# A change to a kernel

A Trainium2 kernel in Tile. Each change is traced through the code before it is run; then its result is given, and at the end why.

## The inputs

From the reference program:

~~~python
kernel_name = 'mk_prb_d1_jaxref_r4_c800f6'
_drawn_inputs = setup_inputs
def setup_inputs(seed: int=0):
    np.random.seed(seed)
    _w = jnp.asarray
    def _L0_attn_setup():
        import jax, jax.numpy as jnp
        import numpy as np
        B, S, D = (2, 512, 256)
        N_HEADS, N_KV_HEADS = (16, 4)
        HEAD_DIM = D // N_HEADS
        KV_GROUPS = N_HEADS // N_KV_HEADS
        ROPE_BASE = 10000.0
        def _apply_rope(t, cos, sin):
            t1, t2 = jnp.split(t, 2, axis=-1)
            return jnp.concatenate([t1 * cos - t2 * sin, t1 * sin + t2 * cos], axis=-1)
        key = jax.random.key(seed)
        ks = jax.random.split(key, 5)
        s = 0.02
        return {'x': jax.random.normal(ks[0], (B, S, D), dtype=jnp.float32), 'wq': jax.random.normal(ks[1], (D, D), dtype=jnp.float32) * s, 'wk': jax.random.normal(ks[2], (D, N_KV_HEADS * HEAD_DIM), dtype=jnp.float32) * s, 'wv': jax.random.normal(ks[3], (D, N_KV_HEADS * HEAD_DIM), dtype=jnp.float32) * s, 'wo': jax.random.normal(ks[4], (D, D), dtype=jnp.float32) * s}
    _L0_attn_in = _L0_attn_setup()
    def _L0_ffn_setup():
        import jax, jax.numpy as jnp
        import numpy as np
        B, N, D = (4, 512, 256)
        SPARSITY = 0.01
        key = jax.random.key(seed)
        k1, k2, k3 = jax.random.split(key, 3)
        x = jax.random.normal(k1, (B, N, D), dtype=jnp.float32)
        spatial = jax.random.normal(k2, (D, D), dtype=jnp.float32) * 0.02
        freq = jnp.fft.fft(spatial, axis=-1)
        k = int(D * SPARSITY)
        mag = jnp.abs(freq)
        kth = jax.lax.top_k(mag, k)[0][:, -1:]
        w_sparse = jnp.where(mag >= kth, freq, 0.0 + 0j)
        bias = jax.random.normal(k3, (D,), dtype=jnp.float32) * 0.01
        return {'x': x, 'w_freq_real': jnp.real(w_sparse).astype(jnp.float32), 'w_freq_imag': jnp.imag(w_sparse).astype(jnp.float32), 'bias': bias}
    _L0_ffn_in = _L0_ffn_setup()
    _d = {'L0_attn_x': _L0_attn_in['x'], 'L0_attn_wq': _L0_attn_in['wq'], 'L0_attn_wk': _L0_attn_in['wk'], 'L0_attn_wv': _L0_attn_in['wv'], 'L0_attn_wo': _L0_attn_in['wo'], 'L0_ffn_w_freq_real': _L0_ffn_in['w_freq_real'], 'L0_ffn_w_freq_imag': _L0_ffn_in['w_freq_imag'], 'L0_ffn_bias': _L0_ffn_in['bias']}
    _x0 = _d['L0_attn_x']
    _d['L0_attn_x'] = jax.random.normal(jax.random.fold_in(jax.random.key(seed), 1), (2, 2048, 256), dtype=_x0.dtype)
    del _x0
    return _d
def setup_inputs(seed=0):
    import zlib
    import numpy as np
    out = dict(_drawn_inputs(seed))
    spreads = {}
    factors = {'L0_attn_wq': 8.0,
     'L0_attn_wk': 8.0,
     'L0_attn_wv': 8.0,
     'L0_attn_wo': 8.0,
     'L0_ffn_bias': 27.383}
    for name, (base, spread) in spreads.items():
        noise = np.random.default_rng([zlib.crc32(name.encode()), seed]).standard_normal(out[name].shape)
        drawn = base * np.exp(spread * noise) if base else spread * noise
        out[name] = jnp.asarray(drawn.astype(out[name].dtype))
    for name, factor in factors.items():
        out[name] = (out[name] * factor).astype(out[name].dtype)
    return out
~~~

## The kernel

This version passes the check below.

~~~python
from contextlib import ExitStack
import numpy as np
import concourse.bass as bass
import concourse.tile as tile
from concourse import mybir
from concourse.masks import make_identity
from concourse._compat import with_exitstack
F32 = mybir.dt.float32
BF16 = mybir.dt.bfloat16
AF = mybir.ActivationFunctionType
ALU = mybir.AluOpType
AX = mybir.AxisListType
PSUM = bass.MemoryType.PSUM
P = 128
EPS = 1e-5
NEG = -1e30
@with_exitstack
def tile_attn_plus_spectral_ffn(
    ctx: ExitStack,
    tc: tile.TileContext,
    x: bass.AP,
    wq: bass.AP,
    wk: bass.AP,
    wv: bass.AP,
    wo: bass.AP,
    w_re: bass.AP,
    w_im: bass.AP,
    bias: bass.AP,
    rope: bass.AP,
    dft: bass.AP,
    out: bass.AP,
):
    nc = tc.nc
    _, S, D = x.shape
    B = x.shape[0]
    DH = 16
    HALF = DH // 2
    NKV = wk.shape[1] // DH
    NH = D // DH
    NG = NH // NKV
    KVD = NKV * DH
    QD = 32
    SB = 512
    NI = SB // P
    NJ = S // SB
    NK = D // P
    SCALE = DH ** -0.5
    NC = NK + 1
    HP = P // 2
    QPART = "hhmhmlm"
    KPART = "hmhlmhl"
    KC = DH * len(QPART)
    KA = KC + 3
    blocks = [(b, j) for j in range(NJ) for b in range(B)]
    NB = len(blocks)
    at_block = {bj: n for n, bj in enumerate(blocks)}
    const = ctx.enter_context(tc.tile_pool(name="const", bufs=1))
    work = ctx.enter_context(tc.tile_pool(name="work", bufs=1))
    ps_st = ctx.enter_context(tc.tile_pool(name="ps_st", bufs=3, space=PSUM))
    ps_s = ctx.enter_context(tc.tile_pool(name="ps_s", bufs=2, space=PSUM))
    ps_av = ctx.enter_context(tc.tile_pool(name="ps_av", bufs=1, space=PSUM))
    def pair_bank(name, dt=F32):
        return ps_s.tile([P, 2, SB * 4 // mybir.dt.size(dt)], dt, tag="s", name=name)
    order = ctx.enter_context(tc.manual_schedule())
    def block_rows(n):
        b, j = blocks[n]
        return x[b, j * SB : (j + 1) * SB, :].rearrange("(i p) d -> p i d", p=P)
    xt = {}
    def load_x(n):
        xt[n] = work.tile([P, NI, D], F32, tag="xt", bufs=2, name=f"xt{n}")
        nc.sync.dma_start(out=xt[n], in_=block_rows(n))
    load_x(0)
    wk_sb = const.tile([P, NK, KVD], F32, name="wk_sb")
    nc.scalar.dma_start(out=wk_sb, in_=wk.rearrange("(c p) n -> p c n", p=P))
    wq_sb = const.tile([P, NK, D], F32, name="wq_sb")
    nc.scalar.dma_start(out=wq_sb, in_=wq.rearrange("(c p) n -> p c n", p=P))
    trig = const.tile([P, S // P, 3, HALF], F32, name="trig")
    nc.sync.dma_start(out=trig, in_=rope.rearrange("p (t k d) -> p t k d", k=3, d=HALF))
    wv_sb = const.tile([P, NK, KVD], F32, name="wv_sb")
    nc.scalar.dma_start(out=wv_sb, in_=wv.rearrange("(c p) n -> p c n", p=P))
    load_x(1)
    ident = const.tile([P, P], F32, name="ident")
    make_identity(nc, ident)
    neg_half = const.tile([P, NI], F32, name="neg_half")
    nc.gpsimd.memset(neg_half, -0.5)
    spec = {}
    for name, src, tag, bufs in (
        ("wre", w_re, "att", 2), ("dc", dft[0], "att", 2),
        ("wim", w_im, "attT", 1), ("ds", dft[1], "avs", 2),
    ):
        spec[name] = work.tile([P, NK, D], F32, tag=tag, bufs=bufs, name=name)
        nc.gpsimd.dma_start(out=spec[name], in_=src.rearrange("(c p) n -> p c n", p=P))
    wo_sb = const.tile([P, NK, D], F32, name="wo_sb")
    nc.gpsimd.dma_start(out=wo_sb, in_=wo.rearrange("(c p) n -> p c n", p=P))
    bias_sb = const.tile([P, D], F32, name="bias_sb")
    nc.gpsimd.dma_start(out=bias_sb, in_=bias.partition_broadcast(P))
    ident_h = const.tile([P, P], BF16, name="ident_h")
    nc.vector.tensor_copy(ident_h, ident)
    masks = []
    for name, sign in (("mask", 1), ("mask_t", -1)):
        m = const.tile([P, P], BF16, tag=name, name=name)
        nc.gpsimd.memset(m, 0.0)
        nc.gpsimd.affine_select(
            out=m, in_=m, pattern=[[-sign, P]], compare_op=ALU.is_ge, fill=NEG, base=0,
            channel_multiplier=sign,
        )
        masks.append(m)
    mask, mask_t = masks
    rstd, shift = {}, {}
    def row_stats(n):
        mv = work.tile([P, NI, 2], F32, tag="mv", bufs=2, name=f"mv{n}")
        for i in range(NI):
            st = work.tile([P, 6], F32, tag="bn", bufs=3, name=f"bn{n}_{i}")
            nc.vector.bn_stats(st, xt[n][:, i, :])
            nc.vector.bn_aggr(mv[:, i, :], st)
        rstd[n] = work.tile([P, NI], F32, tag="rs", bufs=2, name=f"rs{n}")
        nc.gpsimd.tensor_scalar(rstd[n], mv[:, :, 1], EPS, None, ALU.add)
        nc.gpsimd.tensor_tensor(rstd[n], rstd[n], neg_half, ALU.pow)
        shift[n] = work.tile([P, NI], F32, tag="sh", bufs=2, name=f"sh{n}")
        nc.vector.scalar_tensor_tensor(
            shift[n], mv[:, :, 0], -1.0, rstd[n], ALU.mult, ALU.mult
        )
    wp = const.tile([P, NK, NC, P], F32, name="wp")
    def order_weights():
        for f in range(2):
            cols = slice(f * HP, (f + 1) * HP)
            nc.scalar.copy(
                wp[:, :, NK, cols].rearrange("p k (e h) -> p k e h", h=NKV),
                wk_sb.rearrange("p k (h e) -> p k e h", h=NKV),
            )
        for f in range(2):
            cols = slice(f * HP, (f + 1) * HP)
            for k in range(NK):
                nc.scalar.copy(
                    wp[:, k, 0:NK, cols].rearrange("p c (e h) -> p c e h", h=NKV),
                    wq_sb[:, k, :].rearrange("p (c f h e) -> p f c e h", c=NK, f=2, h=NKV)[:, f],
                )
    cs = const.tile([P, NJ, 2, SB], F32, name="cs")
    def rotary_table(j):
        ex = []
        def expand():
            for a in range(2):
                ex.append(work.tile([P, NI, P], F32, tag="raw", bufs=3, name=f"trx{j}_{a}"))
            for f in range(2):
                for a, e, k in ((0, 0, 0), (0, 1, 0), (1, 0, 2), (1, 1, 1)):
                    at = f * HP + e * QD
                    nc.vector.tensor_copy(
                        ex[a][:, :, at : at + QD].rearrange("p i (d h) -> p i d h", h=NKV),
                        trig[:, j * NI : (j + 1) * NI, k, :]
                        .unsqueeze(3)
                        .to_broadcast([P, NI, HALF, NKV]),
                    )
        def turn():
            ps = pair_bank(f"ps_tr{j}")
            for i in range(NI):
                for a in range(2):
                    nc.tensor.transpose(ps[:, a, i * P : (i + 1) * P], ex[a][:, i, :], ident)
            nc.scalar.copy(cs[:, j, :, :], ps)
        return expand, turn
    mff = const.tile([P, NK, D], F32, name="mff")
    def spectral_matrix():
        wre, wim, dc, ds_ = (spec[k] for k in ("wre", "wim", "dc", "ds"))
        neg_s = work.tile([P, NK, D], F32, tag="xr", bufs=3, name="neg_s")
        at_ = work.tile([P, NK, D], F32, tag="xr", bufs=3, name="at_")
        et_ = work.tile([P, NK, D], F32, tag="xr", bufs=3, name="et_")
        nc.gpsimd.tensor_scalar(neg_s, ds_, -1.0, None, ALU.mult)
        pieces = []
        def left(o, dst, parts):
            cols = slice(o * P, (o + 1) * P)
            ps = pair_bank(f"ps_ff{o}")[:, 0, :D]
            for a, (w, f) in enumerate(parts):
                for c in range(NK):
                    nc.tensor.matmul(
                        ps, w[:, c, cols], f[:, c, :],
                        start=(a == 0 and c == 0), stop=(a == 1 and c == NK - 1),
                    )
            nc.scalar.mul(dst[:, o, :], ps, 1.0 / D)
        def right(r):
            cols = slice(r * P, (r + 1) * P)
            ps = pair_bank(f"ps_mff{r}")[:, 0, :D]
            for a, (w, f) in enumerate(((at_, dc), (et_, neg_s))):
                for c in range(NK):
                    nc.tensor.matmul(
                        ps, w[:, c, cols], f[:, c, :],
                        start=(a == 0 and c == 0), stop=(a == 1 and c == NK - 1),
                    )
            nc.scalar.copy(mff[:, r, :], ps)
        for o in range(NK):
            pieces.append(lambda o=o: left(o, at_, ((wre, dc), (wim, ds_))))
            pieces.append(lambda o=o: left(o, et_, ((wim, dc), (wre, neg_s))))
        for r in range(NK):
            pieces.append(lambda r=r: right(r))
        return pieces
    xnT, va, kst, qst = {}, {}, {}, {}
    def project(n):
        b, j = blocks[n]
        eng = nc.vector if n == 0 else nc.gpsimd
        raw, sw, part = {}, {}, {}
        def norm():
            for i in range(NI):
                eng.tensor_scalar(
                    xt[n][:, i, :], xt[n][:, i, :], rstd[n][:, i : i + 1], shift[n][:, i : i + 1],
                    ALU.mult, ALU.add,
                )
            va[n] = const.tile([P, NI, NKV, QD], F32, tag=f"va{n}", name=f"va{n}")
            nc.gpsimd.memset(va[n], 1.0)
            kst[n] = const.tile([P, NKV, SB], BF16, tag=f"kst{n}", name=f"kst{n}")
            nc.gpsimd.memset(kst[n][96:P, :, :], 1.0)
        def transpose_x():
            xnT[n] = work.tile([P, NK, SB], F32, tag="xnT", bufs=3, name=f"xnT{n}")
            ps = pair_bank(f"ps_x{n}")
            for c in range(NK):
                for i in range(NI):
                    nc.tensor.transpose(
                        ps[:, c, i * P : (i + 1) * P], xt[n][:, i, c * P : (c + 1) * P], ident
                    )
            if n == 0:
                nc.scalar.copy(xnT[n][:, 0, :], ps[:, 0, :])
                nc.vector.tensor_copy(xnT[n][:, 1, :], ps[:, 1, :])
            else:
                nc.scalar.copy(xnT[n], ps)
        def features(c):
            ps = pair_bank(f"ps_q{n}_{c}")[:, 0, :]
            for k in range(NK):
                nc.tensor.matmul(
                    ps, wp[:, k, c, :], xnT[n][:, k, :], start=(k == 0), stop=(k == NK - 1)
                )
            raw[c] = work.tile([P, SB], F32, tag="raw", bufs=3, name=f"raw{n}_{c}")
            nc.scalar.copy(raw[c], ps)
            sw[c] = work.tile([P, SB], F32, tag="sw", bufs=3, name=f"sw{n}_{c}")
            for at in range(0, P, HP):
                one, two = slice(at, at + QD), slice(at + QD, at + HP)
                nc.sync.dma_start(out=sw[c][one, :], in_=raw[c][two, :])
                nc.sync.dma_start(out=sw[c][two, :], in_=raw[c][one, :])
        def proj_v():
            ps = pair_bank(f"ps_v{n}")[:, 0, :]
            pv = ps[:, : NI * KVD].rearrange("p (i n) -> p i n", i=NI)
            for i in range(NI):
                for k in range(NK):
                    nc.tensor.matmul(
                        pv[:, i, :], xnT[n][:, k, i * P : (i + 1) * P], wv_sb[:, k, :],
                        start=(k == 0), stop=(k == NK - 1),
                    )
            nc.scalar.copy(va[n][:, :, :, 0:DH], pv.rearrange("p i (h d) -> p i h d", d=DH))
        def queue(f):
            if n == 0:
                return (nc.scalar, nc.gpsimd)[f] if f is not None else nc.sync
            return nc.sync
        def stack(c, a_part):
            src = part[c][:, "hml".index(a_part), :]
            for a in range(len(QPART)):
                rows = slice(a * DH, (a + 1) * DH)
                if c == NK:
                    if KPART[a] == a_part:
                        queue(None).dma_start(out=kst[n][rows, :, :], in_=src[0:HP, :])
                elif QPART[a] == a_part:
                    for f in range(2):
                        q = queue(f if c == 0 else None)
                        q.dma_start(
                            out=qst[n, 2 * c + f][rows, :, :], in_=src[f * HP : (f + 1) * HP, :]
                        )
        def rotate(c):
            ra = work.tile([P, SB], F32, tag="ra", bufs=1, name=f"ra{n}_{c}")
            eng.tensor_tensor(ra, raw[c], cs[:, j, 0, :], ALU.mult)
            eng.tensor_tensor(sw[c], sw[c], cs[:, j, 1, :], ALU.mult)
            eng.tensor_tensor(raw[c], ra, sw[c], ALU.add)
        def split(c):
            if c < NK:
                for g in (2 * c, 2 * c + 1):
                    qst[n, g] = work.tile([P, NKV, SB], BF16, tag="qst", bufs=8, name=f"qst{n}_{g}")
            part[c] = work.tile([P, 3, SB], BF16, tag="part", bufs=3, name=f"part{n}_{c}")
            ra = work.tile([P, SB], F32, tag="ra", bufs=1, name=f"rb{n}_{c}")
            eng.tensor_copy(part[c][:, 0, :], raw[c])
            stack(c, "h")
            eng.tensor_tensor(ra, raw[c], part[c][:, 0, :], ALU.subtract)
            eng.tensor_copy(part[c][:, 1, :], ra)
            stack(c, "m")
            eng.tensor_tensor(part[c][:, 2, :], ra, part[c][:, 1, :], ALU.subtract)
            stack(c, "l")
        return {
            "norm": norm, "x": transpose_x, "v": proj_v,
            **{f"proj{c}": (lambda c=c: features(c)) for c in range(NC)},
            **{f"rot{c}": (lambda c=c: rotate(c)) for c in range(NC)},
            **{f"split{c}": (lambda c=c: split(c)) for c in range(NC)},
        }
    units = [(n, g) for n in range(NB) for g in range(NG)]
    def maxima(n, g):
        b, j = blocks[n]
        t = {}
        slots = []
        def row_max(i, k, pr):
            if "mx" not in t:
                t["mx"] = work.tile([P, NI, NKV, NJ], F32, tag="mx", bufs=3, name=f"mx{n}_{g}")
            wd = SB if k < j else (i + 1) * P
            ps = pair_bank(f"sm{n}_{g}_{i}_{k}_{pr}")
            for e in range(2):
                h = 2 * pr + e
                nc.tensor.matmul(
                    ps[:, e, :wd],
                    qst[n, g][0:KC, h, i * P : (i + 1) * P],
                    kst[at_block[b, k]][0:KC, h, :wd],
                    start=True, stop=(k < j),
                )
                if k == j:
                    nc.tensor.matmul(
                        ps[:, e, wd - P : wd], ident_h, mask, start=False, stop=True
                    )
            nc.vector.tensor_reduce(
                t["mx"][:, i, 2 * pr : 2 * pr + 2, k], ps[:, :, :wd], AX.X, ALU.max
            )
        def parts():
            nm = work.tile([P, NI, NKV], F32, tag="nm", bufs=2, name=f"nm{n}_{g}")
            nc.vector.tensor_reduce(
                nm, t["mx"][:, :, :, : j + 1], AX.X, ALU.max, negate=True
            )
            t["np"] = work.tile([P, NI, 3, NKV], BF16, tag="np", bufs=2, name=f"np{n}_{g}")
            nc.vector.tensor_copy(t["np"][:, :, 0, :], nm)
            nc.vector.tensor_tensor(nm, nm, t["np"][:, :, 0, :], ALU.subtract)
            nc.vector.tensor_copy(t["np"][:, :, 1, :], nm)
            nc.vector.tensor_tensor(t["np"][:, :, 2, :], nm, t["np"][:, :, 1, :], ALU.subtract)
        def spread():
            ps = pair_bank(f"ps_m{n}_{g}", BF16)
            for i in range(NI):
                nc.tensor.transpose(
                    ps[0 : 3 * NKV, 0, i * P : (i + 1) * P],
                    t["np"][:, i, :, :].rearrange("p a h -> p (a h)"),
                    ident_h,
                )
            mt = work.tile([3 * NKV, SB], BF16, tag="mt", bufs=2, name=f"mt{n}_{g}")
            nc.scalar.copy(mt, ps[0 : 3 * NKV, 0, :SB])
            nc.scalar.dma_start(out=qst[n, g][KC:KA, :, :], in_=mt)
        for i in range(NI):
            for k in range(j + 1):
                for pr in range(NKV // 2):
                    slots.append(lambda i=i, k=k, pr=pr: row_max(i, k, pr))
        return slots, parts, spread
    es, av = {}, {}
    def scores(u, t, pr):
        n, g = units[u]
        b, j = blocks[n]
        kb = kst[at_block[b, t // NI]]
        kc = (t % NI) * P
        lo = max(0, t - j * NI) * P
        es[u, t, pr] = work.tile([P, 2, SB], F32, tag="es", bufs=6, name=f"es{u}_{t}_{pr}")
        for e in range(2):
            h = 2 * pr + e
            ps = ps_st.tile([P, SB], F32, tag="st", name=f"st{u}_{t}_{h}")
            nc.tensor.matmul(
                ps[:, lo:], kb[0:KA, h, kc : kc + P], qst[n, g][0:KA, h, lo:],
                start=True, stop=(t < j * NI),
            )
            if t >= j * NI:
                nc.tensor.matmul(ps[:, lo : lo + P], ident_h, mask_t, start=False, stop=True)
            nc.scalar.activation(es[u, t, pr][:, e, lo:], ps[:, lo:], AF.Exp, scale=SCALE)
    def values(u, t):
        n, g = units[u]
        b, j = blocks[n]
        nt = (j + 1) * NI
        if t == 0:
            av[u] = ps_av.tile([P, SB], F32, tag="av", name=f"av{u}")
        lo = max(0, t - j * NI) * P
        for h in range(NKV):
            nc.tensor.matmul(
                av[u][QD * h : QD * (h + 1), lo:],
                va[at_block[b, t // NI]][:, t % NI, h, :],
                es[u, t, h // 2][:, h % 2, lo:],
                start=(t == 0), stop=(t == nt - 1),
            )
    att, attT, avs = {}, {}, {}
    def take(u):
        avs[u] = work.tile([P, SB], F32, tag="avs", bufs=2, name=f"avs{u}")
        nc.scalar.copy(avs[u], av[u])
    def divide(u):
        n, g = units[u]
        if g == 0:
            att[n] = work.tile([P, NI, NG, NKV, DH], F32, tag="att", bufs=2, name=f"att{n}")
        ps = pair_bank(f"ps_a{u}")[:, 0, :].rearrange("p (i h e) -> p i h e", i=NI, h=NKV)
        for i in range(NI):
            nc.tensor.transpose(
                ps[:, i, :, :].rearrange("p h e -> p (h e)"), avs[u][:, i * P : (i + 1) * P], ident
            )
        rc = work.tile([P, NI, NKV], F32, tag="rc", bufs=2, name=f"rc{u}")
        nc.vector.reciprocal(rc, ps[:, :, :, DH])
        nc.vector.tensor_tensor(
            att[n][:, :, g], ps[:, :, :, 0:DH],
            rc.unsqueeze(3).to_broadcast([P, NI, NKV, DH]), ALU.mult,
        )
    def turn_back(n, c):
        if c == 0:
            attT[n] = work.tile([P, NK, SB], F32, tag="attT", bufs=1, name=f"attT{n}")
        ps = pair_bank(f"ps_t{n}_{c}")[:, 0, :]
        for i in range(NI):
            nc.tensor.transpose(
                ps[:, i * P : (i + 1) * P],
                att[n][:, i, 2 * c : 2 * c + 2].rearrange("p g h e -> p (g h e)"), ident,
            )
        nc.scalar.copy(attT[n][:, c, :], ps)
    xr = {}
    def residual(n, r):
        b, j = blocks[n]
        xr[n, r] = work.tile([P, 2, D], F32, tag="xr", bufs=3, name=f"xr{n}_{r}")
        at = j * SB + 2 * r * P
        nc.sync.dma_start(
            out=xr[n, r], in_=x[b, at : at + 2 * P, :].rearrange("(i p) d -> p i d", p=P)
        )
        nc.gpsimd.tensor_tensor(
            xr[n, r], xr[n, r], bias_sb.unsqueeze(1).to_broadcast([P, 2, D]), ALU.add
        )
    def output(n, i):
        b, j = blocks[n]
        r, e = divmod(i, 2)
        po = pair_bank(f"po{n}_{i}")[:, 0, :D]
        cols = slice(i * P, (i + 1) * P)
        pairs = [(xnT[n][:, c, cols], mff[:, c, :]) for c in range(NK)]
        pairs += [(attT[n][:, c, cols], wo_sb[:, c, :]) for c in range(NK)]
        for a, (lhs, rhs) in enumerate(pairs):
            nc.tensor.matmul(po, lhs, rhs, start=(a == 0), stop=(a == len(pairs) - 1))
        nc.vector.tensor_tensor(xr[n, r][:, e, :], po, xr[n, r][:, e, :], ALU.add)
        if e == 1:
            at = j * SB + 2 * r * P
            nc.sync.dma_start(
                out=out[b, at : at + 2 * P, :].rearrange("(i p) d -> p i d", p=P), in_=xr[n, r]
            )
    LEAD = 1.3
    LAG = 2
    steps = [(u, t) for u, (n, g) in enumerate(units) for t in range((blocks[n][1] + 1) * NI)]
    first = {}
    for at, (u, t) in enumerate(steps):
        first.setdefault(u, at)
    first[len(units)] = len(steps)
    todo = {}
    def when(at, what):
        todo.setdefault(at, []).append(what)
    def step_at(units_done):
        u = min(max(units_done, 0.0), float(len(units)))
        k = min(int(u), len(units) - 1)
        return first[k] + (u - k) * (first[k + 1] - first[k])
    made = [maxima(n, g) for n, g in units]
    a_list, a_upto = [], [0]
    for u, (slots, parts, spread) in enumerate(made):
        for k, s in enumerate(slots):
            a_list.append(s)
            if u and k == 1:
                a_list.append(made[u - 1][2])
        a_list.append(parts)
        a_upto.append(len(a_list))
    a_list.append(made[-1][2])
    a_upto[-1] = len(a_list)
    def a_target(units_done):
        u = min(units_done, float(len(units)))
        k = min(int(u), len(units) - 1)
        return int(a_upto[k] + (u - k) * (a_upto[k + 1] - a_upto[k]))
    p = [project(n) for n in range(NB)]
    def run(n, *names):
        for name in names:
            p[n][name]()
    done = 0
    def run_a(upto):
        nonlocal done
        while done < upto:
            a_list[done]()
            done += 1
    K, Q0, Q1 = NK, 0, 1
    row_stats(0)
    order_weights()
    run(0, "norm")
    expand, turn = rotary_table(0)
    expand()
    run(0, "x", f"proj{K}")
    turn()
    run(0, f"proj{Q0}")
    row_stats(1)
    run(1, "norm")
    run(0, f"rot{K}", f"split{K}", f"proj{Q1}", f"rot{Q0}", f"split{Q0}", "v")
    run(0, f"rot{Q1}", f"split{Q1}")
    load_x(2)
    fill = [p[1][name] for name in ("x", f"proj{K}", f"proj{Q0}", f"proj{Q1}", "v")]
    fill.append(lambda: run(1, *[f"{w}{c}" for c in (K, Q0, Q1) for w in ("rot", "split")]))
    fill += spectral_matrix()
    fill.pop(0)()
    fill.pop(0)()
    first_a = a_target(LEAD)
    for k in range(first_a):
        run_a(k + 1)
        if k % 2 and fill:
            fill.pop(0)()
    for what in fill:
        what()
    PLAN = (
        (16, "stats"), (15, "norm"), (12, "x"), (11, f"proj{K}"), (10, f"proj{Q0}"),
        (10, f"rot{K}"), (10, f"split{K}"), (9, f"proj{Q1}"), (8, "v"), (8, f"rot{Q0}"),
        (7, f"split{Q0}"), (5, f"rot{Q1}"), (4, f"split{Q1}"),
    )
    for n in range(2, NB):
        at = int(step_at(NG * n - LEAD - 0.2))
        p[n]["stats"] = lambda n=n: row_stats(n)
        if n > 2:
            when(max(0, at - 22), lambda n=n: load_x(n))
        if n % B == 0:
            expand, turn = rotary_table(n // B)
            when(at - 18, expand)
            when(at - 15, turn)
        for ahead, name in PLAN:
            when(at - ahead, p[n][name])
    for u, (n, g) in enumerate(units):
        end = first[u + 1]
        when(end + LAG - 1, lambda u=u: take(u))
        when(end + LAG, lambda u=u: divide(u))
        if g % 2:
            when(end + LAG + 2, lambda n=n, c=g // 2: turn_back(n, c))
        if g == NG - 1:
            for r in range(NI // 2):
                when(end + LAG - 4 + r, lambda n=n, r=r: residual(n, r))
            for i in range(NI):
                when(end + LAG + 3 + i, lambda n=n, i=i: output(n, i))
    last = max(max(todo), len(steps) + LAG)
    for at in range(last + 1):
        if at < len(steps):
            u, t = steps[at]
            frac = u + (t + 1) / (first[u + 1] - first[u])
            upto = a_target(frac + LEAD)
            scores(u, t, 0)
        if 0 <= at - LAG < len(steps):
            values(*steps[at - LAG])
        if at < len(steps):
            scores(u, t, 1)
            run_a(upto)
        for what in todo.get(at, []):
            what()
_INS = [
    "L0_attn_x", "L0_attn_wq", "L0_attn_wk", "L0_attn_wv", "L0_attn_wo",
    "L0_ffn_w_freq_real", "L0_ffn_w_freq_imag", "L0_ffn_bias",
]
def _rope_table(s, half):
    freq = np.float32(1.0) / np.float32(10000.0) ** (
        np.arange(half, dtype=np.float32) / np.float32(half)
    )
    ang = (np.arange(s, dtype=np.float32)[:, None] * freq[None, :]).astype(np.float64)
    t = np.stack([np.cos(ang), np.sin(ang), -np.sin(ang)], axis=1).astype(np.float32)
    return np.ascontiguousarray(t.reshape(s // P, P, 3 * half).transpose(1, 0, 2)).reshape(P, -1)
def _dft_table(d):
    k = np.outer(np.arange(d), np.arange(d)) % d
    ang = 2.0 * np.pi * k / d
    return np.stack([np.cos(ang), np.sin(ang)]).astype(np.float32)
def kernel(**inputs):
    import concourse.bacc as _bacc
    from concourse.bass_utils import run_bass_kernel_spmd as _run
    nc = _bacc.Bacc("TRN2", target_bir_lowering=False, num_devices=1)
    arrays, args = {}, []
    def give(name, a):
        a = np.ascontiguousarray(a)
        arrays[name] = a
        args.append(nc.dram_tensor(name, a.shape, mybir.dt.from_np(a.dtype), kind="ExternalInput").ap())
    for name in _INS:
        give(f"in_{name}_dram", inputs[name])
    b, s, d = inputs["L0_attn_x"].shape
    give("rope_dram", _rope_table(s, 8))
    give("dft_dram", _dft_table(d))
    args.append(nc.dram_tensor("out_0_dram", (b, s, d), F32, kind="ExternalOutput").ap())
    with tile.TileContext(nc) as tc:
        tile_attn_plus_spectral_ffn(tc, *args)
    r = _run(nc, [arrays], core_ids=[0])
    return r.results[0]["out_0_dram"]
~~~

## The check

Each version is built for the chip and then run in the instruction-level simulator with its race detector on. The run must end, and the outputs must be finite and agree with the reference within bounds. A version can fail by a data race, a semaphore race, a deadlock, NaN or inf, wrong values, a read of memory that it has not written, or a refusal by the build. The simulator fills memory that was never written with NaN and refuses most reads of bytes that still belong to an earlier tile. Tile gives a tile its slot at its first write; tiles of one tag take their slots in the order in which the code first writes them, while other ready work may be reordered; a deadlock over slots is found when the kernel is built.

## Change 1, to the kernel above

~~~diff
--- before.py
+++ after.py
@@ -59,8 +59,8 @@
     ps_st = ctx.enter_context(tc.tile_pool(name="ps_st", bufs=3, space=PSUM))
     ps_s = ctx.enter_context(tc.tile_pool(name="ps_s", bufs=2, space=PSUM))
     ps_av = ctx.enter_context(tc.tile_pool(name="ps_av", bufs=1, space=PSUM))
-    def pair_bank(name, dt=F32):
-        return ps_s.tile([P, 2, SB * 4 // mybir.dt.size(dt)], dt, tag="s", name=name)
+    def bank(name, dt=F32):
+        return ps_st.tile([P, SB * 4 // mybir.dt.size(dt)], dt, tag="st", name=name)
     order = ctx.enter_context(tc.manual_schedule())
     def block_rows(n):
         b, j = blocks[n]
@@ -96,16 +96,18 @@
     nc.gpsimd.dma_start(out=bias_sb, in_=bias.partition_broadcast(P))
     ident_h = const.tile([P, P], BF16, name="ident_h")
     nc.vector.tensor_copy(ident_h, ident)
-    masks = []
-    for name, sign in (("mask", 1), ("mask_t", -1)):
-        m = const.tile([P, P], BF16, tag=name, name=name)
-        nc.gpsimd.memset(m, 0.0)
-        nc.gpsimd.affine_select(
-            out=m, in_=m, pattern=[[-sign, P]], compare_op=ALU.is_ge, fill=NEG, base=0,
-            channel_multiplier=sign,
+    mask = const.tile([P, P], BF16, name="mask")
+    nc.gpsimd.memset(mask, 0.0)
+    nc.gpsimd.affine_select(
+        out=mask, in_=mask, pattern=[[-1, P]], compare_op=ALU.is_ge, fill=NEG, base=0,
+        channel_multiplier=1,
+    )
+    swap = const.tile([P, P], F32, name="swap")
+    for e in range(2):
+        nc.vector.tensor_copy(
+            swap.rearrange("p (a e q) -> p a e q", e=2, q=QD)[:, :, e, :],
+            ident.rearrange("p (a e q) -> p a e q", e=2, q=QD)[:, :, 1 - e, :],
         )
-        masks.append(m)
-    mask, mask_t = masks
     rstd, shift = {}, {}
     def row_stats(n):
         mv = work.tile([P, NI, 2], F32, tag="mv", bufs=2, name=f"mv{n}")
@@ -151,11 +153,11 @@
                         .to_broadcast([P, NI, HALF, NKV]),
                     )
         def turn():
-            ps = pair_bank(f"ps_tr{j}")
-            for i in range(NI):
-                for a in range(2):
-                    nc.tensor.transpose(ps[:, a, i * P : (i + 1) * P], ex[a][:, i, :], ident)
-            nc.scalar.copy(cs[:, j, :, :], ps)
+            for a in range(2):
+                ps = bank(f"ps_tr{j}_{a}")
+                for i in range(NI):
+                    nc.tensor.transpose(ps[:, i * P : (i + 1) * P], ex[a][:, i, :], ident)
+                nc.scalar.copy(cs[:, j, a, :], ps)
         return expand, turn
     mff = const.tile([P, NK, D], F32, name="mff")
     def spectral_matrix():
@@ -167,7 +169,7 @@
         pieces = []
         def left(o, dst, parts):
             cols = slice(o * P, (o + 1) * P)
-            ps = pair_bank(f"ps_ff{o}")[:, 0, :D]
+            ps = bank(f"ps_ff{o}")[:, :D]
             for a, (w, f) in enumerate(parts):
                 for c in range(NK):
                     nc.tensor.matmul(
@@ -177,7 +179,7 @@
             nc.scalar.mul(dst[:, o, :], ps, 1.0 / D)
         def right(r):
             cols = slice(r * P, (r + 1) * P)
-            ps = pair_bank(f"ps_mff{r}")[:, 0, :D]
+            ps = bank(f"ps_mff{r}")[:, :D]
             for a, (w, f) in enumerate(((at_, dc), (et_, neg_s))):
                 for c in range(NK):
                     nc.tensor.matmul(
@@ -195,45 +197,53 @@
     def project(n):
         b, j = blocks[n]
         eng = nc.vector if n == 0 else nc.gpsimd
-        raw, sw, part = {}, {}, {}
+        raw, sw, swp, part = {}, {}, {}, {}
+        def ones():
+            e = nc.vector if n < 2 else nc.gpsimd
+            va[n] = const.tile([P, NI, NKV, QD], F32, tag=f"va{n}", name=f"va{n}")
+            e.memset(va[n], 1.0)
+            kst[n] = const.tile([P, NKV, SB], BF16, tag=f"kst{n}", name=f"kst{n}")
+            for h in range(NKV):
+                e.memset(kst[n][96:P, h, :], 1.0)
         def norm():
             for i in range(NI):
                 eng.tensor_scalar(
                     xt[n][:, i, :], xt[n][:, i, :], rstd[n][:, i : i + 1], shift[n][:, i : i + 1],
                     ALU.mult, ALU.add,
                 )
-            va[n] = const.tile([P, NI, NKV, QD], F32, tag=f"va{n}", name=f"va{n}")
-            nc.gpsimd.memset(va[n], 1.0)
-            kst[n] = const.tile([P, NKV, SB], BF16, tag=f"kst{n}", name=f"kst{n}")
-            nc.gpsimd.memset(kst[n][96:P, :, :], 1.0)
         def transpose_x():
             xnT[n] = work.tile([P, NK, SB], F32, tag="xnT", bufs=3, name=f"xnT{n}")
-            ps = pair_bank(f"ps_x{n}")
             for c in range(NK):
+                ps = bank(f"ps_x{n}_{c}")
                 for i in range(NI):
                     nc.tensor.transpose(
-                        ps[:, c, i * P : (i + 1) * P], xt[n][:, i, c * P : (c + 1) * P], ident
-                    )
-            if n == 0:
-                nc.scalar.copy(xnT[n][:, 0, :], ps[:, 0, :])
-                nc.vector.tensor_copy(xnT[n][:, 1, :], ps[:, 1, :])
-            else:
-                nc.scalar.copy(xnT[n], ps)
+                        ps[:, i * P : (i + 1) * P], xt[n][:, i, c * P : (c + 1) * P], ident
+                    )
+                nc.scalar.copy(xnT[n][:, c, :], ps)
         def features(c):
-            ps = pair_bank(f"ps_q{n}_{c}")[:, 0, :]
+            ps = bank(f"ps_q{n}_{c}")
             for k in range(NK):
                 nc.tensor.matmul(
                     ps, wp[:, k, c, :], xnT[n][:, k, :], start=(k == 0), stop=(k == NK - 1)
                 )
             raw[c] = work.tile([P, SB], F32, tag="raw", bufs=3, name=f"raw{n}_{c}")
             nc.scalar.copy(raw[c], ps)
+        def other_half(c):
             sw[c] = work.tile([P, SB], F32, tag="sw", bufs=3, name=f"sw{n}_{c}")
+            if n < 2:
+                ps = bank(f"ps_sw{n}_{c}")
+                nc.tensor.matmul(ps, swap, raw[c], start=True, stop=True)
+                if n == 0:
+                    swp[c] = ps
+                else:
+                    nc.scalar.copy(sw[c], ps)
+                return
             for at in range(0, P, HP):
                 one, two = slice(at, at + QD), slice(at + QD, at + HP)
                 nc.sync.dma_start(out=sw[c][one, :], in_=raw[c][two, :])
                 nc.sync.dma_start(out=sw[c][two, :], in_=raw[c][one, :])
         def proj_v():
-            ps = pair_bank(f"ps_v{n}")[:, 0, :]
+            ps = bank(f"ps_v{n}")
             pv = ps[:, : NI * KVD].rearrange("p (i n) -> p i n", i=NI)
             for i in range(NI):
                 for k in range(NK):
@@ -242,9 +252,13 @@
                         start=(k == 0), stop=(k == NK - 1),
                     )
             nc.scalar.copy(va[n][:, :, :, 0:DH], pv.rearrange("p i (h d) -> p i h d", d=DH))
-        def queue(f):
-            if n == 0:
-                return (nc.scalar, nc.gpsimd)[f] if f is not None else nc.sync
+        turn = []
+        def queue(g):
+            if n == 0 and g == 1:
+                return nc.gpsimd
+            if n == 0 and g < 1:
+                turn.append(g)
+                return (nc.sync, nc.scalar)[len(turn) % 2]
             return nc.sync
         def stack(c, a_part):
             src = part[c][:, "hml".index(a_part), :]
@@ -252,17 +266,15 @@
                 rows = slice(a * DH, (a + 1) * DH)
                 if c == NK:
                     if KPART[a] == a_part:
-                        queue(None).dma_start(out=kst[n][rows, :, :], in_=src[0:HP, :])
+                        queue(-1).dma_start(out=kst[n][rows, :, :], in_=src[0:HP, :])
                 elif QPART[a] == a_part:
-                    for f in range(2):
-                        q = queue(f if c == 0 else None)
-                        q.dma_start(
-                            out=qst[n, 2 * c + f][rows, :, :], in_=src[f * HP : (f + 1) * HP, :]
-                        )
+                    for g in (2 * c, 2 * c + 1):
+                        at = g % 2 * HP
+                        queue(g).dma_start(out=qst[n, g][rows, :, :], in_=src[at : at + HP, :])
         def rotate(c):
             ra = work.tile([P, SB], F32, tag="ra", bufs=1, name=f"ra{n}_{c}")
             eng.tensor_tensor(ra, raw[c], cs[:, j, 0, :], ALU.mult)
-            eng.tensor_tensor(sw[c], sw[c], cs[:, j, 1, :], ALU.mult)
+            eng.tensor_tensor(sw[c], swp.get(c, sw[c]), cs[:, j, 1, :], ALU.mult)
             eng.tensor_tensor(raw[c], ra, sw[c], ALU.add)
         def split(c):
             if c < NK:
@@ -278,7 +290,8 @@
             eng.tensor_tensor(part[c][:, 2, :], ra, part[c][:, 1, :], ALU.subtract)
             stack(c, "l")
         return {
-            "norm": norm, "x": transpose_x, "v": proj_v,
+            "ones": ones, "norm": norm, "x": transpose_x, "v": proj_v,
+            **{f"swap{c}": (lambda c=c: other_half(c)) for c in range(NC)},
             **{f"proj{c}": (lambda c=c: features(c)) for c in range(NC)},
             **{f"rot{c}": (lambda c=c: rotate(c)) for c in range(NC)},
             **{f"split{c}": (lambda c=c: split(c)) for c in range(NC)},
@@ -287,27 +300,36 @@
     def maxima(n, g):
         b, j = blocks[n]
         t = {}
-        slots = []
+        slots, slots_done = [], []
         def row_max(i, k, pr):
-            if "mx" not in t:
-                t["mx"] = work.tile([P, NI, NKV, NJ], F32, tag="mx", bufs=3, name=f"mx{n}_{g}")
             wd = SB if k < j else (i + 1) * P
-            ps = pair_bank(f"sm{n}_{g}_{i}_{k}_{pr}")
-            for e in range(2):
+            ps = []
+            def head(e):
+                if e == 0:
+                    if not slots_done:
+                        t["mx"] = work.tile(
+                            [P, NI, NKV, NJ], F32, tag="mx", bufs=3, name=f"mx{n}_{g}"
+                        )
+                    slots_done.append(1)
+                    ps.append(
+                        ps_s.tile([P, 2, SB], F32, tag="s", name=f"sm{n}_{g}_{i}_{k}_{pr}")
+                    )
                 h = 2 * pr + e
                 nc.tensor.matmul(
-                    ps[:, e, :wd],
+                    ps[0][:, e, :wd],
                     qst[n, g][0:KC, h, i * P : (i + 1) * P],
                     kst[at_block[b, k]][0:KC, h, :wd],
                     start=True, stop=(k < j),
                 )
                 if k == j:
                     nc.tensor.matmul(
-                        ps[:, e, wd - P : wd], ident_h, mask, start=False, stop=True
-                    )
-            nc.vector.tensor_reduce(
-                t["mx"][:, i, 2 * pr : 2 * pr + 2, k], ps[:, :, :wd], AX.X, ALU.max
-            )
+                        ps[0][:, e, wd - P : wd], ident_h, mask, start=False, stop=True
+                    )
+                if e == 1:
+                    nc.vector.tensor_reduce(
+                        t["mx"][:, i, 2 * pr : 2 * pr + 2, k], ps[0][:, :, :wd], AX.X, ALU.max
+                    )
+            return [lambda: head(0), lambda: head(1)]
         def parts():
             nm = work.tile([P, NI, NKV], F32, tag="nm", bufs=2, name=f"nm{n}_{g}")
             nc.vector.tensor_reduce(
@@ -319,39 +341,42 @@
             nc.vector.tensor_copy(t["np"][:, :, 1, :], nm)
             nc.vector.tensor_tensor(t["np"][:, :, 2, :], nm, t["np"][:, :, 1, :], ALU.subtract)
         def spread():
-            ps = pair_bank(f"ps_m{n}_{g}", BF16)
+            ps = bank(f"ps_m{n}_{g}", BF16)
             for i in range(NI):
                 nc.tensor.transpose(
-                    ps[0 : 3 * NKV, 0, i * P : (i + 1) * P],
+                    ps[0 : 3 * NKV, i * P : (i + 1) * P],
                     t["np"][:, i, :, :].rearrange("p a h -> p (a h)"),
                     ident_h,
                 )
             mt = work.tile([3 * NKV, SB], BF16, tag="mt", bufs=2, name=f"mt{n}_{g}")
-            nc.scalar.copy(mt, ps[0 : 3 * NKV, 0, :SB])
+            nc.scalar.copy(mt, ps[0 : 3 * NKV, :SB])
             nc.scalar.dma_start(out=qst[n, g][KC:KA, :, :], in_=mt)
         for i in range(NI):
             for k in range(j + 1):
                 for pr in range(NKV // 2):
-                    slots.append(lambda i=i, k=k, pr=pr: row_max(i, k, pr))
+                    slots.append(row_max(i, k, pr))
         return slots, parts, spread
     es, av = {}, {}
-    def scores(u, t, pr):
+    def scores(u, t, h):
         n, g = units[u]
         b, j = blocks[n]
         kb = kst[at_block[b, t // NI]]
         kc = (t % NI) * P
         lo = max(0, t - j * NI) * P
-        es[u, t, pr] = work.tile([P, 2, SB], F32, tag="es", bufs=6, name=f"es{u}_{t}_{pr}")
-        for e in range(2):
-            h = 2 * pr + e
-            ps = ps_st.tile([P, SB], F32, tag="st", name=f"st{u}_{t}_{h}")
-            nc.tensor.matmul(
-                ps[:, lo:], kb[0:KA, h, kc : kc + P], qst[n, g][0:KA, h, lo:],
-                start=True, stop=(t < j * NI),
+        pr, e = divmod(h, 2)
+        if e == 0:
+            es[u, t, pr] = work.tile([P, 2, SB], F32, tag="es", bufs=6, name=f"es{u}_{t}_{pr}")
+        ps = ps_st.tile([P, SB], F32, tag="st", name=f"st{u}_{t}_{h}")
+        nc.tensor.matmul(
+            ps[:, lo:], kb[0:KA, h, kc : kc + P], qst[n, g][0:KA, h, lo:], start=True, stop=True
+        )
+        nc.scalar.activation(es[u, t, pr][:, e, lo:], ps[:, lo:], AF.Exp, scale=SCALE)
+        if e == 1 and t >= j * NI:
+            nc.gpsimd.affine_select(
+                out=es[u, t, pr][:, :, lo : lo + P], in_=es[u, t, pr][:, :, lo : lo + P],
+                pattern=[[0, 2], [1, P]], compare_op=ALU.is_ge, fill=0.0, base=0,
+                channel_multiplier=-1,
             )
-            if t >= j * NI:
-                nc.tensor.matmul(ps[:, lo : lo + P], ident_h, mask_t, start=False, stop=True)
-            nc.scalar.activation(es[u, t, pr][:, e, lo:], ps[:, lo:], AF.Exp, scale=SCALE)
     def values(u, t):
         n, g = units[u]
         b, j = blocks[n]
@@ -374,7 +399,7 @@
         n, g = units[u]
         if g == 0:
             att[n] = work.tile([P, NI, NG, NKV, DH], F32, tag="att", bufs=2, name=f"att{n}")
-        ps = pair_bank(f"ps_a{u}")[:, 0, :].rearrange("p (i h e) -> p i h e", i=NI, h=NKV)
+        ps = bank(f"ps_a{u}").rearrange("p (i h e) -> p i h e", i=NI, h=NKV)
         for i in range(NI):
             nc.tensor.transpose(
                 ps[:, i, :, :].rearrange("p h e -> p (h e)"), avs[u][:, i * P : (i + 1) * P], ident
@@ -388,7 +413,7 @@
     def turn_back(n, c):
         if c == 0:
             attT[n] = work.tile([P, NK, SB], F32, tag="attT", bufs=1, name=f"attT{n}")
-        ps = pair_bank(f"ps_t{n}_{c}")[:, 0, :]
+        ps = bank(f"ps_t{n}_{c}")
         for i in range(NI):
             nc.tensor.transpose(
                 ps[:, i * P : (i + 1) * P],
@@ -406,23 +431,25 @@
         nc.gpsimd.tensor_tensor(
             xr[n, r], xr[n, r], bias_sb.unsqueeze(1).to_broadcast([P, 2, D]), ALU.add
         )
-    def output(n, i):
+    def output(n, i, terms):
         b, j = blocks[n]
         r, e = divmod(i, 2)
-        po = pair_bank(f"po{n}_{i}")[:, 0, :D]
+        po = bank(f"po{n}_{i}_{terms[0]}")[:, :D]
         cols = slice(i * P, (i + 1) * P)
         pairs = [(xnT[n][:, c, cols], mff[:, c, :]) for c in range(NK)]
-        pairs += [(attT[n][:, c, cols], wo_sb[:, c, :]) for c in range(NK)]
-        for a, (lhs, rhs) in enumerate(pairs):
-            nc.tensor.matmul(po, lhs, rhs, start=(a == 0), stop=(a == len(pairs) - 1))
+        if NK in terms or NK + 1 in terms:
+            pairs += [(attT[n][:, c, cols], wo_sb[:, c, :]) for c in range(NK)]
+        for a in terms:
+            nc.tensor.matmul(po, *pairs[a], start=(a == terms[0]), stop=(a == terms[-1]))
         nc.vector.tensor_tensor(xr[n, r][:, e, :], po, xr[n, r][:, e, :], ALU.add)
-        if e == 1:
+        if terms[-1] == 2 * NK - 1 and (e == 1 or n == NB - 1):
             at = j * SB + 2 * r * P
-            nc.sync.dma_start(
-                out=out[b, at : at + 2 * P, :].rearrange("(i p) d -> p i d", p=P), in_=xr[n, r]
-            )
-    LEAD = 1.3
+            to = out[b, at : at + 2 * P, :].rearrange("(i p) d -> p i d", p=P)
+            one = slice(e, 2) if n == NB - 1 else slice(0, 2)
+            nc.sync.dma_start(out=to[:, one, :], in_=xr[n, r][:, one, :])
     LAG = 2
+    AHEAD = (3, 5, 5, 5)
+    RATE = 2.2
     steps = [(u, t) for u, (n, g) in enumerate(units) for t in range((blocks[n][1] + 1) * NI)]
     first = {}
     for at, (u, t) in enumerate(steps):
@@ -430,37 +457,54 @@
     first[len(units)] = len(steps)
     todo = {}
     def when(at, what):
-        todo.setdefault(at, []).append(what)
-    def step_at(units_done):
-        u = min(max(units_done, 0.0), float(len(units)))
-        k = min(int(u), len(units) - 1)
-        return first[k] + (u - k) * (first[k + 1] - first[k])
+        todo.setdefault(max(0, at), []).append(what)
     made = [maxima(n, g) for n, g in units]
-    a_list, a_upto = [], [0]
+    a_list, a_from = [], []
     for u, (slots, parts, spread) in enumerate(made):
-        for k, s in enumerate(slots):
-            a_list.append(s)
-            if u and k == 1:
-                a_list.append(made[u - 1][2])
-        a_list.append(parts)
-        a_upto.append(len(a_list))
-    a_list.append(made[-1][2])
-    a_upto[-1] = len(a_list)
-    def a_target(units_done):
-        u = min(units_done, float(len(units)))
-        k = min(int(u), len(units) - 1)
-        return int(a_upto[k] + (u - k) * (a_upto[k + 1] - a_upto[k]))
+        a_from.append(len(a_list))
+        for k, (one, two) in enumerate(slots):
+            then = []
+            if u and k == 2:
+                then.append(made[u - 1][2])
+            if k == len(slots) - 1:
+                then.append(parts)
+                if u == len(units) - 1:
+                    then.append(spread)
+            a_list.append((one, two, then))
+    a_from.append(len(a_list))
+    due = [0.0] * (len(steps) + 1)
+    for u in range(len(units)):
+        at = max(0, first[u] - AHEAD[blocks[units[u][0]][1]])
+        due[at] = max(due[at], a_from[u + 1])
+    due[0] = max(due[0], a_from[1] + 6)
+    due[len(steps)] = len(a_list)
+    for at in range(len(steps) - 1, -1, -1):
+        due[at] = max(due[at], due[at + 1] - RATE)
+    for at in range(len(steps)):
+        due[at + 1] = max(due[at], due[at + 1])
+    due = [int(d) for d in due]
+    done = 0
+    half = False
+    def a_half():
+        nonlocal done, half
+        one, two, then = a_list[done]
+        if half:
+            two()
+            done += 1
+            for what in then:
+                what()
+        else:
+            one()
+        half = not half
+    def run_a(upto):
+        while done < upto:
+            a_half()
     p = [project(n) for n in range(NB)]
     def run(n, *names):
         for name in names:
             p[n][name]()
-    done = 0
-    def run_a(upto):
-        nonlocal done
-        while done < upto:
-            a_list[done]()
-            done += 1
     K, Q0, Q1 = NK, 0, 1
+    run(0, "ones")
     row_stats(0)
     order_weights()
     run(0, "norm")
@@ -468,38 +512,37 @@
     expand()
     run(0, "x", f"proj{K}")
     turn()
-    run(0, f"proj{Q0}")
+    run(0, f"swap{K}", f"proj{Q0}")
     row_stats(1)
-    run(1, "norm")
-    run(0, f"rot{K}", f"split{K}", f"proj{Q1}", f"rot{Q0}", f"split{Q0}", "v")
+    run(0, f"rot{K}", f"swap{Q0}", f"split{K}")
+    run(1, "ones", "norm")
+    run(0, f"proj{Q1}", f"rot{Q0}", f"split{Q0}", f"swap{Q1}", "v")
+    run(1, "x", f"proj{K}", f"swap{K}")
     run(0, f"rot{Q1}", f"split{Q1}")
     load_x(2)
-    fill = [p[1][name] for name in ("x", f"proj{K}", f"proj{Q0}", f"proj{Q1}", "v")]
-    fill.append(lambda: run(1, *[f"{w}{c}" for c in (K, Q0, Q1) for w in ("rot", "split")]))
-    fill += spectral_matrix()
-    fill.pop(0)()
-    fill.pop(0)()
-    first_a = a_target(LEAD)
-    for k in range(first_a):
-        run_a(k + 1)
-        if k % 2 and fill:
-            fill.pop(0)()
-    for what in fill:
-        what()
+    run(1, f"rot{K}", f"split{K}", f"proj{Q0}", f"swap{Q0}", f"rot{Q0}", f"split{Q0}")
+    run_a(a_from[1])
+    run(1, f"proj{Q1}", "v", f"swap{Q1}")
+    run_a(due[0])
+    when(2, p[1][f"rot{Q1}"])
+    when(4, p[1][f"split{Q1}"])
+    for k, piece in enumerate(spectral_matrix()):
+        when(2 * k + 3, piece)
     PLAN = (
-        (16, "stats"), (15, "norm"), (12, "x"), (11, f"proj{K}"), (10, f"proj{Q0}"),
-        (10, f"rot{K}"), (10, f"split{K}"), (9, f"proj{Q1}"), (8, "v"), (8, f"rot{Q0}"),
-        (7, f"split{Q0}"), (5, f"rot{Q1}"), (4, f"split{Q1}"),
+        (18, "stats"), (17, "norm"), (17, "ones"), (14, "x"), (13, f"proj{K}"), (13, f"swap{K}"),
+        (12, f"proj{Q0}"), (12, f"swap{Q0}"), (11, f"proj{Q1}"), (11, f"swap{Q1}"), (10, "v"),
+        (11, f"rot{K}"), (11, f"split{K}"), (9, f"rot{Q0}"), (8, f"split{Q0}"), (6, f"rot{Q1}"),
+        (5, f"split{Q1}"),
     )
     for n in range(2, NB):
-        at = int(step_at(NG * n - LEAD - 0.2))
+        at = next(k for k, d in enumerate(due) if d >= a_from[NG * n])
         p[n]["stats"] = lambda n=n: row_stats(n)
         if n > 2:
-            when(max(0, at - 22), lambda n=n: load_x(n))
+            when(at - 24, lambda n=n: load_x(n))
         if n % B == 0:
             expand, turn = rotary_table(n // B)
-            when(at - 18, expand)
-            when(at - 15, turn)
+            when(at - 20, expand)
+            when(at - 17, turn)
         for ahead, name in PLAN:
             when(at - ahead, p[n][name])
     for u, (n, g) in enumerate(units):
@@ -510,21 +553,28 @@
             when(end + LAG + 2, lambda n=n, c=g // 2: turn_back(n, c))
         if g == NG - 1:
             for r in range(NI // 2):
-                when(end + LAG - 4 + r, lambda n=n, r=r: residual(n, r))
+                when(end - 12 + r, lambda n=n, r=r: residual(n, r))
+            whole = tuple(range(2 * NK))
             for i in range(NI):
-                when(end + LAG + 3 + i, lambda n=n, i=i: output(n, i))
+                if n < NB - 1:
+                    when(end + LAG + 3 + i, lambda n=n, i=i: output(n, i, whole))
+                else:
+                    when(end - 8 + i, lambda n=n, i=i: output(n, i, whole[:-1]))
+                    when(end + LAG + 3, lambda n=n, i=i: output(n, i, whole[-1:]))
     last = max(max(todo), len(steps) + LAG)
     for at in range(last + 1):
         if at < len(steps):
-            u, t = steps[at]
-            frac = u + (t + 1) / (first[u + 1] - first[u])
-            upto = a_target(frac + LEAD)
-            scores(u, t, 0)
-        if 0 <= at - LAG < len(steps):
+            upto = due[at + 1]
+            extra = upto - done
+            for h in range(NKV):
+                scores(*steps[at], h)
+                if extra > h // 2:
+                    a_half()
+                if h == 1 and at >= LAG:
+                    values(*steps[at - LAG])
+            run_a(upto)
+        elif at - LAG < len(steps):
             values(*steps[at - LAG])
-        if at < len(steps):
-            scores(u, t, 1)
-            run_a(upto)
         for what in todo.get(at, []):
             what()
 _INS = [
~~~

### Trace

1. The diff, hunk by hunk.
   - `pair_bank` (tag "s", two banks) becomes `bank` (tag "st", one bank, 3 slots).
   - `mask_t` goes; `swap` [P,P] F32 is new.
   - `turn`, `left`, `right`, `transpose_x`, `features`, `proj_v`, `spread`, `divide`, `turn_back` and `output` move to `bank`.
   - `ones` is split from `norm`. `other_half` is new: PSUM `swp[c]` for n=0, a scalar copy for n=1, DMAs for the rest.
   - `queue` and `stack` pick different DMA queues.
   - `row_max` is split into two heads.
   - `scores` runs per head, with `affine_select` on `es` after Exp.
   - `output` takes `terms`. `residual` moves to `end - 12 + r`.
   - The pacing (`due`, `a_half`, PLAN) is new, and the spectral pieces move into the main loop at `2 * k + 3`.

2. PSUM banks. "st" has 3 × 1, "s" has 2 × 2 and "av" has 1, so 8 in total, the count that the Trainium skill's PSUM page gives. `bank(..., BF16)` is 1024 × 2 = 2048 bytes, one bank. The space closes.

3. `swap`. The view `p (a e q)` with q=32 exchanges column groups 0/1 and 2/3 of `ident`, so the matmul swaps 32-row groups within each 64. The DMAs did the same thing. `swap` is written after `make_identity` and before its first use. `eng` is vector for n=0, and `swp` is the only PSUM operand of its multiply. It closes.

4. Does a long-lived `swp` starve "st"? In order: `sw0_1` is written after `q0_1`, then `v0`, `x1_0`, `x1_1`, `q1_2` and `sw1_2`, and only then does `rot1` of block 0 read it. It pins one of three slots. The other two are drained by scalar copies that do not depend on `rot1`. It closes.

5. Tag "raw", 3 slots. First writes: trx0_0, trx0_1, raw0_K, raw0_Q0, raw0_Q1, raw1_K, raw1_Q0, raw1_Q1. raw1_K reuses a slot after `split` K of block 0, which precedes it in code. raw1_Q0 and raw1_Q1 follow splits that also precede them. It closes.

6. The mask after Exp. `affine_select` keeps −p + q ≥ 0, so query q ≥ key p, on exactly `lo : lo + P` for both heads once e=1 is written. Could Exp overflow on unmasked keys? Projected entries have deviation about 0.16 × 16 = 2.56, so scaled scores have about 6.5. Only the first rows of a sequence have a max over few keys, and differences near 60 stay below 88. It closes as unlikely.

7. Pacing numbers. Units at j=0 have 4 steps, so `first` = 0, 4, 8, 12, 16, 20, … and `first[8]` = 32. `due[27]` = 80, and going back at 2.2 gives `due[0]` = 20 and `due[20]` = 64 = `a_from[8]`, so block 2 has `at` = 20. Its PLAN runs from step 2 (`stats`) to step 15 (`split1`). At step 15 `qst2_2` and `qst2_3` need slots of `qst0_2` and `qst0_3`. Unit 3 finishes its scores at step 15, before the `todo` list. It closes.

8. The spectral pieces borrow slots of working tags: "att" (`wre`, `dc`), "attT" (`wim`), "avs" (`ds`) and "xr" (`neg_s`, `at_`, `et_`). Before the change, `for what in fill: what()` finished the last of the six before the main loop. Now `when(2 * k + 3, piece)` places them thus:
   - step 3: `left(0, at_)`; step 5: `left(0, et_)`;
   - step 7: `left(1, at_)`; step 9: `left(1, et_)`;
   - steps 11 and 13: `right(0)`, `right(1)`.
   Do working tiles of the same tags arrive in between?

9. Tag "xr", `bufs=3`. `neg_s` is first written by `nc.gpsimd.tensor_scalar(neg_s, ...)` when `spectral_matrix()` is called, before the loop. `at_` is first written by `nc.scalar.mul(dst[:, o, :], ...)` at step 3.
   For n=0, g=3 is unit 3, with `end = first[4] = 16`. `when(end - 12 + r, ...)` puts `residual(0, 0)` at step 4 and `residual(0, 1)` at step 5. At step 4 `nc.sync.dma_start(out=xr[n, r], ...)` first writes `xr0_0`, which takes the third slot. `et_` has only been declared; its first write is at step 5. So the first-write order is `neg_s`, `at_`, `xr0_0`, `et_`, and `et_` needs one of three occupied slots.

10. Who frees a slot?
   - `neg_s` is read in `right` (`(et_, neg_s)`), so it lives until steps 11 and 13.
   - `at_` is read in `right` (`(at_, dc)`), likewise. Both calls also read `et_`.
   - `xr0_0` is read last by the output DMA of `output(0, 1)`, at step 22. That follows the add of `po`, whose matmuls read `mff[:, c, :]`, and `mff` is written only by `right`.
   So `et_` waits for `neg_s` or `at_`, which wait for `right`, which waits for `et_`. Or it waits for `xr0_0`, which waits for `output`, then `mff`, `right` and again `et_`. Every way out returns to `et_`.
   Could reordering break this? Tiles of one tag are first written in code order, so `et_` cannot pass `xr0_0`. The cycle is of data and slots, not of queue order, and it holds on every schedule.

11. Does the old placement explain why it passed? Residuals were at `end + LAG - 4 + r`, which is step 14, and all spectral pieces ran before step 0. Three "xr" slots then held `neg_s`, `at_` and `et_` first, and they were free before any residual. The disagreement comes from this change alone.

12. Tag "att", `bufs=2`. `wre` is read until step 9 and `dc` until step 13. `divide(0)` at `end + LAG` = 6 first writes `att0` with both slots held. If vector keeps code order, the row-max reductions of steps 7 to 9 queue behind that write. PE then fills the two "s" slots and never reaches the step 9 piece. Under `tc.manual_schedule()` vector does keep code order, so it is a second hazard.

13. "attT": `attT0` is first written at step 12, and `wim` is last read at step 9. "avs": `ds` is last read at step 7, and `avs1` is written at step 9. Both close.

14. `output` with `terms`. For the last block, `whole[:-1]` includes term 2, which reads `attT` chunk 0. Its `turn_back(7, 0)` is at the end of unit 29 plus 4, before `end - 8` of unit 31. `whole[-1:]` runs at `end + LAG + 3`, after `turn_back` at `end + LAG + 2`. It closes.

15. Weighing. The "xr" cycle is certain: four tiles of a three-slot tag, the fourth needed before any of the first three can be released. The "att" hazard would end the same way. No refused operand, uninitialised read or wrong value was found ahead of them. The forecast is a deadlock over slots, found when the kernel is built.

Verdict before the run: it deadlocks (chance of passing: 3 in 100).

### Result

The version deadlocked.

~~~text
DeadlockException: Deadlock detected!
Tile av1_896 (needed by I-897, InstMatmult from kernel.py::388) is waiting for a slot of tag 'av' of pool 'ps_av' (bufs=1); all of that tag's slots are held by av0_658.
Tile et__568 (needed by I-876, InstActivation from kernel.py::179) is waiting for a slot of tag 'xr' of pool 'work' (bufs=3); all of that tag's slots are held by at__567, neg_s_566, xr0_0_828.
If the tiles on a line above must be live at the same time, raise bufs= for their tag or give some of them another tag.
  line 610, in kernel: with tile.TileContext(nc) as tc:
~~~

## Trying a fix

Steps 9 and 10 found this: `et__568` finds all three "xr" slots held by `at__567`, `neg_s_566` and `xr0_0_828`; the `av1_896` line follows, because `take(0)` queues behind that scalar write. Later residuals are one cure for block 0, and earlier spectral pieces are one for step 12's "att" hazard.

~~~diff
--- before.py
+++ after.py
@@ -528,5 +528,5 @@
     when(4, p[1][f"split{Q1}"])
     for k, piece in enumerate(spectral_matrix()):
-        when(2 * k + 3, piece)
+        when(k + 1, piece)
     PLAN = (
         (18, "stats"), (17, "norm"), (17, "ones"), (14, "x"), (13, f"proj{K}"), (13, f"swap{K}"),
@@ -554,5 +554,5 @@
         if g == NG - 1:
             for r in range(NI // 2):
-                when(end - 12 + r, lambda n=n, r=r: residual(n, r))
+                when(end - (12 if n >= B else 2) + r, lambda n=n, r=r: residual(n, r))
             whole = tuple(range(2 * NK))
             for i in range(NI):
~~~

The pieces end at step 6 and residuals of block 0 start at step 14, so "xr" is free. `wre` is last read at step 4, before `att0` at step 6. Block 1 moves to steps 30 and 31: at step 21 its second load would have preceded the store that frees its slot, issued at step 22 on the same queue. No memory is added. Denser early pieces share "st", whose readers all follow at once; an unseen fault behind the deadlock is the remaining risk. Chance of passing: 87 in 100.

The patched version passed the check.

The run confirms the two edits together, in the simulator and not on a chip. It proves neither alone, nor the predicted clash of block 1's loads at step 21. The fault is cured for the check without extra memory. Given up are the two-step spacing of the spectral pieces and the earlier residual loads of blocks 0 and 1. One correction: "whose readers all follow at once" is false of block 0's `swp[1]`, which waits for `rot1`.

## Why change 1 failed

The deciding rule, stated in the check, is that tiles of one tag are first written in code order. Here a working tile was written between temporaries that must be live together. It took the tag's last slot, and the release of every holder needed the tile that was left waiting.

Before change 1 the lines were protected because all the spectral pieces were issued from `fill` ahead of the main loop, the first two between calls of `run_a` and the rest by `for what in fill: what()`, and block 0's residuals began at step 14, after every spectral reader.

On a chip. The build stops while the instructions are being ordered, so no program exists and nothing reaches a chip.

The trace in hindsight. The forecast was right. Step 9 decided it and step 10 closed the cycle. The trace did not foresee the reported 'av' wait.

Step 12's second hazard, `att0` needing a slot of `wre` or `dc` at step 6, is neither confirmed nor refuted by the runs. The patched version does not have it in that form: `wre` is last read at step 4 and `dc` at step 6, in a piece queued before `divide(0)`. The passing run gives no direct measure of the overflow estimate in step 6, and the patched version keeps that mask after Exp.

To carry over. When setup pieces that borrow slots of a working tag are moved into the main loop, list the first writes of that tag in code order and count its slots. Where a tile finds every slot held, follow each holder's release to see whether it needs the waiting tile. A working tile between temporaries that must be live together is harmless if a slot is left over or if some holder is released without the waiting tile and without work that keeps code order behind its first write on the same queue.
